# A change to a kernel

A Trainium2 kernel in Tile for eight cores. Each change is traced through the code before it is run; then its result is given, and at the end why.

## The inputs

From the reference program:

~~~python
kernel_name = 'mk_audio_tower_d2_tok_audfeat4096_r4_3700bc'
~~~

The reference program's inputs, by name, type and shape, before any split over the cores:

~~~text
x: bfloat16 [16, 64, 2048]
L0_tok_conv_in_w: bfloat16 [128, 64, 7]
L0_tok_dw_w: bfloat16 [128, 1, 5]
L0_tok_dw_b: bfloat16 [128]
L0_tok_pw_w: bfloat16 [128, 128, 1]
L0_tok_gn1_w: bfloat16 [128]
L0_tok_gn1_b: bfloat16 [128]
L0_tok_gn2_w: bfloat16 [128]
L0_tok_gn2_b: bfloat16 [128]
L0_attn_Wq: bfloat16 [4096, 1024]
L0_attn_Wk: bfloat16 [1024, 1024]
L0_attn_Wv: bfloat16 [1024, 1024]
L0_attn_Wo: bfloat16 [1024, 4096]
L0_ffn_route_w: bfloat16 [8, 1024]
L0_ffn_A: bfloat16 [8, 16, 1024]
L0_ffn_Bw: bfloat16 [8, 1024, 16]
L1_ffn_W: bfloat16 [1024, 1024]
L1_ffn_b: bfloat16 [1024]
L1_ffn_Wq: bfloat16 [256, 1024]
L1_ffn_Wk: bfloat16 [256, 1024]
L1_ffn_A: bfloat16 [8, 16, 1024]
L1_ffn_Bm: bfloat16 [8, 1024, 16]
~~~

## The kernel

This version passes the check below.

~~~python
import contextlib
import ml_dtypes
import numpy as np
import concourse.bass as bass
import concourse.tile as tile
from concourse import mybir
from concourse.libnrt import PhysicalAddress, get_dma_mask_from_physical, logical_to_physical_core_id
F32 = mybir.dt.float32
BF = mybir.dt.bfloat16
I32 = mybir.dt.int32
U32 = mybir.dt.uint32
ALU = mybir.AluOpType
ACT = mybir.ActivationFunctionType
AX = mybir.AxisListType
GROUPS = [list(range(8))]
ALL = ("core_a", "core_b", "hbm")
EPS = 1e-5
RSQRT_MAGIC = 520030195.48
RSQRT_C0 = (0.5 * 0.5 ** (1.0 / 3.0)) ** (1.0 / 3.0)
D = 1024
def input_shard_spec():
    return {
        "x": (ALL, None, None),
        "L0_attn_Wq": (ALL, None),
        "L0_attn_Wk": (ALL, None),
        "L0_attn_Wv": (ALL, None),
        "L0_attn_Wo": (None, ALL),
        "L0_ffn_A": (ALL, None, None),
        "L0_ffn_Bw": (None, ALL, None),
        "L1_ffn_W": (ALL, None),
        "L1_ffn_Wq": (ALL, None),
        "L1_ffn_Wk": (ALL, None),
        "L1_ffn_A": (ALL, None, None),
        "L1_ffn_Bm": (None, ALL, None),
    }
def _consts():
    bf = ml_dtypes.bfloat16
    t = np.arange(128, dtype=np.float64)
    inv = 1.0 / 500000.0 ** (np.arange(0, 128, 2, dtype=np.float64) / 128)
    ang = np.concatenate([inv, inv])[:, None] * t[None, :]
    cos, sin = np.cos(ang) * 128.0 ** -0.25, np.sin(ang) * 128.0 ** -0.25
    sgn = np.where(np.arange(128) < 64, 1.0, -1.0)[:, None]
    sq = np.concatenate([np.eye(128), cos, sin, sin * sgn], axis=1)
    n = np.arange(512)
    even, odd = np.arange(0, 512, 2), np.arange(1, 512, 2)
    cols = []
    for f in (even, odd):
        th = 2 * np.pi * ((n[:, None] * f[None, :]) % D) / D
        fc, fs = np.cos(th), np.sin(th)
        if f[0] == 0:
            fc[:, 0] = (-1.0) ** n
        cols += [fc, fs]
    fwd = np.concatenate(cols, axis=1).reshape(4, 128, D).transpose(1, 0, 2).reshape(128, 4 * D)
    lag = np.arange(1, 513)
    f = np.concatenate([even, odd])
    inv_c = np.cos(2 * np.pi * ((f[:, None] * lag[None, :]) % D) / D) * (2.0 / D)
    inv_c[0] = (-1.0) ** lag / D
    inv_c = inv_c.reshape(4, 128, 512).transpose(1, 0, 2).reshape(128, 2048)
    return sq.astype(bf), fwd.astype(bf), inv_c.astype(bf)
def kernel(tc, ins, outs):
    nc = tc.nc
    out = outs[0]
    sq_np, fwd_np, inv_np = _consts()
    sq_d = nc.inline_tensor(sq_np, name="c_sq")
    fwd_d = nc.inline_tensor(fwd_np, name="c_fwd")
    inv_d = nc.inline_tensor(inv_np, name="c_inv")
    zd = [nc.dram_tensor(f"zd{b}", [128 * 2048, 1], BF) for b in range(2)]
    with (
        tc.sbuf_pool(name="const", bufs=1) as cp,
        tc.sbuf_pool(name="big", bufs=1) as big,
        tc.sbuf_pool(name="src", bufs=1) as sp,
        tc.sbuf_pool(name="keep", bufs=1) as kp,
        tc.sbuf_pool(name="small", bufs=4) as sm,
        tc.psum_pool(name="ps", bufs=6) as pm,
        tc.psum_pool(name="pt", bufs=2) as pt,
    ):
        def psum():
            return pm.tile([128, 512], F32, name="m", tag="m")
        def psum_t():
            return pt.tile([128, 1024], BF, name="t", tag="t")
        def rsqrt_steps(z, v, neg_var=False):
            ve = sm.tile([128, 1], F32, name="ve")
            t = sm.tile([128, 1], F32, name="tt")
            if neg_var:
                nc.vector.tensor_scalar(ve[:], v, 0.0, EPS, ALU.min, ALU.subtract)
            else:
                nc.vector.tensor_scalar(ve[:], v, -1.0, EPS, ALU.mult, ALU.subtract)
            yield
            nc.vector.tensor_scalar(z[:].bitcast(I32), ve[:].bitcast(I32), -0.5, RSQRT_MAGIC, ALU.mult, ALU.add)
            yield
            c = RSQRT_C0
            for _ in range(2):
                nc.vector.scalar_tensor_tensor(t[:], z[:], ve[:], z[:], ALU.mult, ALU.mult)
                yield
                nc.vector.scalar_tensor_tensor(z[:], t[:], 3.0 * c * c, z[:], ALU.add, ALU.mult)
                yield
                c = 2.0 * c ** 3
        def rsqrt(v, neg_var=False):
            z = sm.tile([128, 1], F32, name="z")
            run(rsqrt_steps(z, v, neg_var))
            return z
        def stats(chunks):
            st = sm.tile([128, 4, 6], F32, name="st")
            for i, c in enumerate(chunks):
                nc.vector.bn_stats(st[:, i, :], c)
            mv = sm.tile([128, 2], F32, name="mv")
            nc.vector.bn_aggr(mv[:], st[:, : len(chunks), :].rearrange("p a b -> p (a b)"))
            return mv
        def run(*gens):
            live = list(gens)
            while live:
                live = [g for g in live if next(g, live) is not live]
        def transpose8(xn, dst3):
            for half in range(2):
                p = psum_t()
                for k in range(4):
                    c = half * 512 + k * 128
                    nc.tensor.transpose(p[:, k * 128:(k + 1) * 128], xn[:, c:c + 128], ident)
                copy = nc.scalar.copy if half else nc.vector.tensor_copy
                copy(dst3[:, half * 4:half * 4 + 4, :], p[:, 0:512].rearrange("p (k t) -> p k t", k=4))
        x2t = kp.tile([128, 2, 2056], BF, name="x2t", tag="x2")
        nc.vector.memset(x2t[:, :, 0:4], 0.0)
        nc.vector.memset(x2t[:, :, 2048:2056], 0.0)
        warm = cp.tile([1, 2], F32, name="warm")
        nc.vector.memset(warm[:], 0.0)
        wz = kp.tile([128, 512], BF, name="wz", tag="pe", bufs=3)
        nc.gpsimd.memset(wz[:], 0.0)
        csq = cp.tile([128, 512], BF, name="csq")
        nc.sync.dma_start(csq[:, 0:128], sq_d[:, 0:128])
        wc = kp.tile([128, 64, 7], BF, name="wc", tag="qb", bufs=2)
        nc.scalar.dma_start(wc[:], ins["L0_tok_conv_in_w"][:, :, :])
        nc.sync.dma_start(x2t[0:64, 0, 3:2051], ins["x"][0, :, :])
        nc.scalar.dma_start(x2t[64:128, 0, 2:2050], ins["x"][0, :, :])
        pw = kp.tile([128, 128], BF, name="pw")
        nc.scalar.dma_start(pw[:], ins["L0_tok_pw_w"][:, :, 0])
        kvraw = kp.tile([128, 2, 1024], BF, name="kvraw", tag="v")
        nc.sync.dma_start(kvraw[:, 0, :], ins["L0_attn_Wk"][:, :])
        nc.scalar.dma_start(kvraw[:, 1, :], ins["L0_attn_Wv"][:, :])
        nc.sync.dma_start(x2t[0:64, 1, 3:2051], ins["x"][1, :, :])
        nc.scalar.dma_start(x2t[64:128, 1, 2:2050], ins["x"][1, :, :])
        nc.sync.dma_start(csq[:, 128:512], sq_d[:, 128:512])
        ident = csq[:, 0:128]
        cosT = csq[:, 128:256]
        sinT = csq[:, 256:384]
        sinS = csq[:, 384:512]
        dww = cp.tile([128, 5], BF, name="dww")
        nc.gpsimd.dma_start(dww[:], ins["L0_tok_dw_w"][:, 0, :])
        prm = cp.tile([128, 5], BF, name="prm")
        for i, nm in enumerate(["dw_b", "gn1_w", "gn1_b", "gn2_w", "gn2_b"]):
            nc.gpsimd.dma_start(prm[:, i:i + 1], ins[f"L0_tok_{nm}"][:].rearrange("(p o) -> p o", o=1))
        oT0 = sp.tile([128, 8192 // 2], BF, name="oT0", tag="oT0")
        qraw = oT0[:].rearrange("p (a f) -> p a f", a=4)
        for i in range(2):
            nc.sync.dma_start(qraw[:, 2 * i:2 * i + 2, :], ins["L0_attn_Wq"][i * 256:(i + 1) * 256, :].rearrange("(a p) f -> p a f", p=128))
        bw_raw = kp.tile([128, 2, 8, 16], BF, name="bw_raw")
        for i, nm in enumerate(["L0_ffn_Bw", "L1_ffn_Bm"]):
            nc.scalar.dma_start(bw_raw[:, i, :, :], ins[nm].rearrange("e o r -> o e r"))
        wraw = kp.tile([128, 1024], BF, name="wraw", tag="xn", bufs=2)
        nc.sync.dma_start(wraw[:], ins["L1_ffn_W"][:, :])
        fraw = kp.tile([128, 1024], BF, name="fraw", tag="xn", bufs=2)
        nc.gpsimd.dma_start(fraw[0:32, :], ins["L1_ffn_Wq"][:, :])
        nc.gpsimd.dma_start(fraw[32:64, :], ins["L1_ffn_Wk"][:, :])
        nc.gpsimd.dma_start(fraw[64:80, :], ins["L1_ffn_A"][0, :, :])
        nc.gpsimd.dma_start(fraw[80:96, :], ins["L0_ffn_A"][0, :, :])
        rw_raw = kp.tile([64, 128], BF, name="rw_raw")
        nc.scalar.dma_start(rw_raw[:], ins["L0_ffn_route_w"].rearrange("e (k p) -> (e k) p", p=128))
        prf = cp.tile([128, 5], F32, name="prf")
        ones = cp.tile([128, 128], F32, name="ones")
        nc.vector.memset(ones[:], 1.0 / 128.0)
        iota8 = cp.tile([128, 8], F32, name="iota8")
        nc.gpsimd.iota(iota8[:], pattern=[[1, 8]], base=0, channel_multiplier=0, allow_small_or_imprecise_dtypes=True)
        rowoff = cp.tile([128, 2], F32, name="rowoff")
        nc.gpsimd.iota(rowoff[:], pattern=[[1022, 2]], base=1, channel_multiplier=2048, allow_small_or_imprecise_dtypes=True)
        nc.gpsimd.tensor_copy(prf[:], prm[:])
        mA = big.tile([128, 6, 8, 128], BF, name="mA", tag="O0")
        mKV = mA[:, 0:2]
        mQ = mA[:, 2:6]
        mO = sp.tile([128, 4, 1024], BF, name="mO", tag="mO")
        mL = sp.tile([128, 2048], BF, name="mL", tag="mL")
        def wtrans(dst, raw, evac=None):
            p = psum_t()
            for k in range(8):
                nc.tensor.transpose(p[:, k * 128:(k + 1) * 128], raw(k), ident)
            done = lambda evac: evac(dst, p[:].rearrange("p (k o) -> p k o", k=8))
            return done(evac) if evac else done
        def sends(items):
            with tc.collective(replica_groups=GROUPS, shared_outs=[d for d, _ in items], sems=len(items)) as cc:
                incs = [
                    cc.remote_dma_broadcast_einops(d, s, remote_sem=sem, repeat="R p f -> S p R f")
                    for (d, s), sem in zip(items, cc.sems)
                ]
                for (d, _), sem, inc in zip(items, cc.sems, incs):
                    cc.wait_inc(sem, inc, acquire=[d])
        eKV = big.tile([128, 8, 2048], BF, name="eKV", tag="KV")
        eQ = [big.tile([128, 8, 2048], BF, name=f"eQ{i}", tag=f"Q{i}") for i in range(2)]
        eO = [None, None]
        def group_affine(mv, gamma, beta, s, bb, bias=None, idle=0):
            if bias is not None:
                nc.vector.tensor_tensor(mv[:, 0:1], mv[:, 0:1], bias, ALU.add)
                yield
            nc.vector.scalar_tensor_tensor(mv[:, 1:2], mv[:, 0:1], mv[:, 0:1], mv[:, 1:2], ALU.mult, ALU.add)
            p = psum_t()[:].bitcast(F32)
            for _ in range(idle):
                nc.tensor.matmul(p[:, 256:512], wz[:, 0:128], wz[:, 0:256], start=True, stop=True)
            nc.tensor.matmul(p[:, 0:2], ones[:], mv[:], start=True, stop=True)
            yield
            tot = sm.tile([128, 2], F32, name="tot")
            nc.vector.tensor_copy(tot[:], p[:, 0:2])
            yield
            var = sm.tile([128, 1], F32, name="var")
            nc.vector.scalar_tensor_tensor(var[:], tot[:, 0:1], tot[:, 0:1], tot[:, 1:2], ALU.mult, ALU.subtract)
            shift = sm.tile([128, 1], F32, name="shift")
            if bias is not None:
                nc.vector.tensor_tensor(shift[:], bias, tot[:, 0:1], ALU.subtract)
            else:
                nc.vector.tensor_scalar(shift[:], tot[:, 0:1], -1.0, None, ALU.mult)
            yield
            r = sm.tile([128, 1], F32, name="z")
            steps = rsqrt_steps(r, var[:], neg_var=True)
            next(steps)
            nc.vector.tensor_tensor(shift[:], shift[:], gamma, ALU.mult)
            yield
            yield from steps
            nc.vector.tensor_tensor(s[:], r[:], gamma, ALU.mult)
            nc.vector.scalar_tensor_tensor(bb[:], shift[:], r[:], beta, ALU.mult, ALU.add)
        h = [None, None]
        def conv1_mm(b, c, p):
            for m in range(4):
                nc.tensor.matmul(p[:], wcT[:, m, :], x2t[:, b, c * 512 + 2 * m:c * 512 + 2 * m + 512], start=(m == 0), stop=(m == 3))
        def affine_tiles():
            return sm.tile([128, 1], F32, name="gs"), sm.tile([128, 1], F32, name="gb")
        def conv1_gn(mv, s, bb):
            return group_affine(mv, prf[:, 1:2], prf[:, 2:3], s, bb)
        def conv1_pad(b):
            g = kp.tile([128, 2, 1028], BF, name=f"g{b}", tag=f"g{b}")
            nc.vector.memset(g[:, :, 0:1], 0.0)
            nc.vector.memset(g[:, :, 1025:1028], 0.0)
            return g
        def conv1_act(g, pc, s, bb, cs):
            for c in cs:
                nc.scalar.activation(
                    g[:, :, 256 * c + 1:256 * c + 257], pc[c][:].rearrange("p (t r) -> p r t", r=2),
                    ACT.Gelu, bias=bb[:], scale=s[:])
        def conv2_mm(g, c, p):
            for k in range(5):
                o = c * 512 + k // 2
                nc.tensor.matmul(p[:], w2[:, k, :], g[:, k % 2, o:o + 512], start=(k == 0), stop=(k == 4))
        def warmup(n):
            p = psum_t()[:].bitcast(F32)
            for _ in range(n):
                nc.tensor.matmul(p[:], wz[:, 0:128], wz[:], start=True, stop=True)
        def bn(st, i, p):
            nc.vector.bn_stats(st[:, i, :], p[:])
        def bn_sum(st, n):
            mv = sm.tile([128, 2], F32, name="mv")
            nc.vector.bn_aggr(mv[:], st[:, 0:n, :].rearrange("p a b -> p (a b)"))
            return mv
        def conv2_gn(mv, s, bb, idle=0):
            return group_affine(mv, prf[:, 3:4], prf[:, 4:5], s, bb, cbias[:], idle)
        def conv2_act(b, pc, s, bb):
            h[b] = kp.tile([128, 1024], F32, name=f"h{b}", tag=f"h{b}")
            for c in range(2):
                nc.scalar.activation(h[b][:, c * 512:(c + 1) * 512], pc[c][:], ACT.Gelu, bias=bb[:], scale=s[:])
        def norm(b, xn):
            mv = stats([h[b][:, 0:512], h[b][:, 512:1024]])
            yield
            r = sm.tile([128, 1], F32, name="z")
            yield from rsqrt_steps(r, mv[:, 1:2])
            for c in range(2):
                cols = slice(c * 512, (c + 1) * 512)
                nc.vector.tensor_scalar(xn[:, cols], h[b][:, cols], mv[:, 0:1], r[:], ALU.subtract, ALU.mult)
        def qtrans(a, evac):
            wtrans(mQ[:, a], lambda k: qraw[:, a, k * 128:(k + 1) * 128], evac)
        def otrans(i, evac):
            wtrans(mO[:, i, :].rearrange("p (k o) -> p k o", k=8), lambda k: oraw[:, k, i * 128:(i + 1) * 128], evac)
        dve, act = nc.vector.tensor_copy, nc.scalar.copy
        PE_ORDER = {mybir.EngineType.PE}
        ORDERED = {mybir.EngineType.PE, mybir.EngineType.Activation, mybir.EngineType.DVE}
        kvv = eKV[:].rearrange("p r (a k d) -> p r a k d", a=2, k=8)
        def rope_parts(p):
            qb = kp.tile([128, 512], BF, name="qb", tag="qb", bufs=2)
            nc.scalar.copy(qb[:], p[:])
            qc = kp.tile([128, 512], BF, name="qc", bufs=4)
            qs = kp.tile([128, 512], BF, name="qs", bufs=4)
            q3 = qb[:].rearrange("p (a t) -> p a t", a=4)
            nc.vector.tensor_tensor(qc[:].rearrange("p (a t) -> p a t", a=4), q3, cosT.unsqueeze(1).to_broadcast([128, 4, 128]), ALU.mult)
            nc.vector.tensor_tensor(qs[:].rearrange("p (a t) -> p a t", a=4), q3, sinT.unsqueeze(1).to_broadcast([128, 4, 128]), ALU.mult)
            return qc, qs
        def kproj_mm(p, b, j, heads):
            for i in heads:
                for k in range(8):
                    nc.tensor.matmul(p[:, i * 128:(i + 1) * 128], kvv[:, 4 * j + i, 0, k, :], xnT[:, k, b * 128:(b + 1) * 128], start=(k == 0), stop=(k == 7))
        def kproj_out(p):
            kb = kp.tile([128, 4, 128], BF, name="kb", tag="qb", bufs=2)
            nc.scalar.copy(kb[:], p[:].rearrange("p (a t) -> p a t", a=4))
            return kb
        def kproj(b, j):
            p = psum()
            kproj_mm(p, b, j, range(4))
            return kproj_out(p)
        def krope(b, j, kb):
            kc = kp.tile([128, 4, 128], BF, name="kc", tag="qc", bufs=4)
            sw = kp.tile([128, 4, 128], BF, name="sw", tag="qs", bufs=4)
            nc.vector.tensor_tensor(kc[:], kb[:], cosT.unsqueeze(1).to_broadcast([128, 4, 128]), ALU.mult)
            lo, hi = slice(0, 64), slice(64, 128)
            for src, dst in ((lo, hi), (hi, lo)):
                nc.vector.tensor_tensor(sw[dst], kb[src], sinS[src].unsqueeze(1).to_broadcast([64, 4, 128]), ALU.mult)
            ks = (slice(4 * j, 4 * j + 4), slice(b * 128, (b + 1) * 128))
            nc.vector.tensor_tensor(kr[:, ks[0], ks[1]], kc[:], sw[:], ALU.add)
            nc.scalar.copy(krr[lo, ks[0], ks[1]], kr[hi, ks[0], ks[1]])
            nc.scalar.mul(krr[hi, ks[0], ks[1]], kr[lo, ks[0], ks[1]], -1.0)
        def vproj(b, j):
            p = psum()
            for k in range(8):
                nc.tensor.matmul(p[:].rearrange("p (r d) -> p r d", r=4), xnT[:, k, b * 128:(b + 1) * 128], kvv[:, 4 * j:4 * j + 4, 1, k, :], start=(k == 0), stop=(k == 7))
            nc.scalar.copy(v[:, b, 4 * j:4 * j + 4, :], p[:].rearrange("p (r d) -> p r d", r=4))
        def qproj(n):
            i, gq = divmod(n, 2)
            qv = eQ[i // 2][:].rearrange("p r (a k d) -> p r a k d", a=2, k=8)
            parts = []
            for gp in range(2):
                p = psum()
                for j in range(2):
                    for k in range(8):
                        nc.tensor.matmul(p[:, j * 256:(j + 1) * 256], qv[:, 4 * gq + 2 * gp + j, i % 2, k, :], xnT[:, k, :], start=(k == 0), stop=(k == 7))
                parts.append(rope_parts(p))
            return parts
        def scores(n, b, parts):
            gq = n % 2
            ps = psum()
            for j in range(4):
                qc, qs = parts[j // 2]
                sl = slice((j % 2) * 256 + b * 128, (j % 2) * 256 + b * 128 + 128)
                o = ps[:, j * 128:(j + 1) * 128]
                nc.tensor.matmul(o, qc[:, sl], kr[:, 4 * gq + j, b * 128:(b + 1) * 128], start=True, stop=False)
                nc.tensor.matmul(o, qs[:, sl], krr[:, 4 * gq + j, b * 128:(b + 1) * 128], start=False, stop=True)
            nm = sm.tile([128, 4], F32, name="nm")
            nc.vector.tensor_reduce(nm[:], ps[:].rearrange("p (j t) -> p j t", j=4), axis=AX.X, op=ALU.max, negate=True)
            pe = kp.tile([128, 4, 128], BF, name="pe", tag="pe", bufs=3)
            su = sm.tile([128, 4], F32, name="su")
            for j in range(4):
                nc.scalar.activation(pe[:, j, :], ps[:, j * 128:(j + 1) * 128], ACT.Exp, bias=nm[:, j:j + 1], accum_out=su[:, j:j + 1])
            nc.vector.reciprocal(su[:], su[:])
            for j in range(4):
                nc.vector.tensor_scalar(pe[:, j, :], pe[:, j, :], su[:, j:j + 1], None, ALU.mult)
            return pe
        def ptrans(pe):
            pp = psum_t()
            for j in range(4):
                nc.tensor.transpose(pp[:, j * 128:(j + 1) * 128], pe[:, j, :], ident)
            peT = kp.tile([128, 4, 128], BF, name="peT", bufs=2)
            nc.vector.tensor_copy(peT[:], pp[:, 0:512].rearrange("p (j t) -> p j t", j=4))
            return peT
        def av(n, b, peT):
            i, gq = divmod(n, 2)
            pv = psum()
            for j in range(4):
                nc.tensor.matmul(pv[:, j * 128:(j + 1) * 128], v[:, b, 4 * gq + j, :], peT[:, j, :], start=True, stop=True)
            nc.scalar.copy(oT[b][:, i, 4 * gq:4 * gq + 4, :], pv[:].rearrange("p (j t) -> p j t", j=4))
        with tc.manual_schedule(engines=ORDERED):
            nc.scalar.activation(warm[:, 1:2], warm[:, 0:1], ACT.Gelu)
            pwarm = psum()
            for _ in range(5):
                nc.tensor.matmul(pwarm[:], wz[:, 0:128], wz[:], start=True, stop=True)
            wcp = kp.tile([128, 4, 2, 64], BF, name="wcp", tag="pe", bufs=3)
            nc.vector.memset(wcp[:, 3, 1, :], 0.0)
            wcv = wc[:].rearrange("p c k -> p k c")
            nc.vector.tensor_copy(wcp[:, 0:3, :, :], wcv[:, 0:6, :].rearrange("p (m k) c -> p m k c", k=2))
            nc.vector.tensor_copy(wcp[:, 3, 0, :], wcv[:, 6, :])
            wcT = kp.tile([128, 4, 128], BF, name="wcT", tag="pe", bufs=3)
            pwt = psum_t()
            for m in range(4):
                nc.tensor.transpose(pwt[:, m * 128:(m + 1) * 128], wcp[:, m, :, :].rearrange("p k c -> p (k c)"), ident)
            nc.vector.tensor_copy(wcT[:], pwt[:, 0:512].rearrange("p (m o) -> p m o", m=4))
            st = [[sm.tile([128, 4, 6], F32, name="st") for _ in range(2)] for _ in range(2)]
            p0 = [psum() for _ in range(4)]
            p1 = [psum() for _ in range(2)]
            for c in range(4):
                conv1_mm(0, c, p0[c])
                bn(st[0][0], c, p0[c])
            wtrans(mKV[:, 0], lambda k: kvraw[:, 0, k * 128:(k + 1) * 128], act)
            s0 = affine_tiles()
            gn = conv1_gn(bn_sum(st[0][0], 4), *s0)
            next(gn)
            wtrans(mKV[:, 1], lambda k: kvraw[:, 1, k * 128:(k + 1) * 128], act)
            pwt = psum_t()
            nc.tensor.transpose(pwt[:, 0:128], pw[:], ident)
            pwT = kp.tile([128, 128], BF, name="pwT")
            act(pwT[:], pwt[:, 0:128])
            w2 = kp.tile([128, 5, 128], BF, name="w2")
            for k in range(5):
                nc.gpsimd.tensor_scalar(w2[:, k, :], pwT[:], dww[:, k:k + 1], 1.0, ALU.mult, ALU.mult)
            for c in range(2):
                conv1_mm(1, c, p1[c])
            pcb = psum_t()[:].bitcast(F32)
            nc.tensor.matmul(pcb[:, 0:1], pwT[:], prm[:, 0:1], start=True, stop=True)
            cbias = cp.tile([128, 1], F32, name="cbias")
            act(cbias[:], pcb[:, 0:1])
            run(gn)
            g0, g1 = conv1_pad(0), conv1_pad(1)
            conv1_act(g0, p0, *s0, range(4))
            qtrans(0, act)
            qtrans(1, act)
            for c in range(2):
                bn(st[1][0], c, p1[c])
            q0 = [psum() for _ in range(2)]
            p1 += [psum() for _ in range(2)]
            for c in range(2):
                conv2_mm(g0, c, q0[c])
                bn(st[0][1], c, q0[c])
            qtrans(2, act)
            t0 = affine_tiles()
            gn = conv2_gn(bn_sum(st[0][1], 2), *t0, idle=4)
            next(gn)
            next(gn)
            for c in (2, 3):
                conv1_mm(1, c, p1[c])
            oraw = kp.tile([128, 8, 512], BF, name="oraw", tag="x2")
            for j in range(2):
                nc.sync.dma_start(oraw[:, 4 * j:4 * j + 4, :], ins["L0_attn_Wo"][j * 512:(j + 1) * 512, :].rearrange("(c p) d -> p c d", p=128))
            run(gn)
            for c in (2, 3):
                bn(st[1][0], c, p1[c])
            conv2_act(0, q0, *t0)
            qtrans(3, act)
            sends([(eKV[:], mKV.rearrange("p a k d -> p (a k d)"))] + [
                (eQ[i][:], mQ[:, 2 * i:2 * i + 2].rearrange("p a k d -> p (a k d)")) for i in range(2)])
            warmup(4)
            s1 = affine_tiles()
            gn = conv1_gn(bn_sum(st[1][0], 4), *s1)
            wtrans(mL[:, 0:1024].rearrange("p (k o) -> p k o", k=8), lambda k: wraw[:, k * 128:(k + 1) * 128], act)
            xn0 = kp.tile([128, 1024], BF, name="xn", tag="xn", bufs=2)
            nrm = norm(0, xn0)
            next(gn)
            next(nrm)
            warmup(9)
            run(nrm, gn)
            conv1_act(g1, p1, *s1, (0,))
            xnT = kp.tile([128, 8, 256], BF, name="xnT", tag="xnT")
            transpose8(xn0[:], xnT[:, :, 0:128])
            conv1_act(g1, p1, *s1, (1, 2, 3))
            kr = kp.tile([128, 8, 256], BF, name="kr", tag="g0")
            krr = kp.tile([128, 8, 256], BF, name="krr", tag="g1")
            v = kp.tile([128, 2, 8, 128], BF, name="v", tag="v")
            pk = psum()
            kproj_mm(pk, 0, 0, (0, 1))
            q1 = [psum() for _ in range(2)]
            for c in range(2):
                conv2_mm(g1, c, q1[c])
                bn(st[1][1], c, q1[c])
            kproj_mm(pk, 0, 0, (2, 3))
            kk = kproj_out(pk)
            t1 = affine_tiles()
            gn = conv2_gn(bn_sum(st[1][1], 2), *t1)
            pwt = psum_t()
            for k in range(8):
                nc.tensor.transpose(pwt[:, k * 96:(k + 1) * 96], fraw[0:96, k * 128:(k + 1) * 128], ident[0:96, 0:96])
            next(gn)
            next(gn)
            act(mL[:, 1024:1792], pwt[:, 0:768])
            kk2 = kproj(0, 1)
            run(gn)
            vproj(0, 0)
            conv2_act(1, q1, *t1)
            otrans(0, act)
            vproj(0, 1)
            nc.scalar.activation(warm[:, 1:2], warm[:, 0:1], ACT.Exp)
            xn1 = kp.tile([128, 1024], BF, name="xn", tag="xn", bufs=2)
            run(norm(1, xn1))
            transpose8(xn1[:], xnT[:, :, 128:256])
            krope(0, 0, kk)
            krope(0, 1, kk2)
        with tc.manual_schedule(engines=PE_ORDER):
            k10 = kproj(1, 0)
            otrans(1, act)
            k11 = kproj(1, 1)
            krope(1, 0, k10)
            otrans(2, dve)
            otrans(3, act)
            krope(1, 1, k11)
            eO[0] = big.tile([128, 8, 2048], BF, name="eO0", tag="O0")
            sends([(eO[0][:], mO[:, 0:2].rearrange("p a d -> p (a d)"))])
            parts = qproj(0)
            pwt = psum_t()
            for i in range(2):
                nc.tensor.transpose(pwt[:, i * 128:(i + 1) * 128], bw_raw[:, i, :, :].rearrange("p e r -> p (e r)"), ident)
            nc.tensor.transpose(pwt[:, 256:320], rw_raw[:], ident[0:64, 0:64])
            act(mL[:, 1792:2048], pwt[:, 0:256])
            rT = cp.tile([128, 8, 8], BF, name="rT")
            act(rT[:], pwt[:, 256:320].rearrange("p (e k) -> p e k", e=8))
            for j in range(2):
                vproj(1, j)
            oT1 = kp.tile([128, 4, 8, 128], BF, name="oT1", tag="x2")
            oTa = sp.tile([128, 4, 8, 128], BF, name="oTa", tag="oT0")
            oT = [oTa, oT1]
            peT = None
            for n in range(8):
                pes = [scores(n, b, parts) for b in range(2)]
                if n < 7:
                    parts = qproj(n + 1)
                if peT:
                    av(n - 1, 0, peT[0])
                p0 = ptrans(pes[0])
                if peT:
                    av(n - 1, 1, peT[1])
                peT = [p0, ptrans(pes[1])]
            for b in range(2):
                av(7, b, peT[b])
        eO[1] = big.tile([128, 8, 2048], BF, name="eO1", tag="KV")
        sends([(eO[1][:], mO[:, 2:4].rearrange("p a d -> p (a d)"))])
        eL = big.tile([128, 8, 2048], BF, name="eL", tag="Q0")
        sends([(eL[:], mL[:])])
        tbl = big.tile([128, 16, 1024], BF, name="tbl", tag="Q1")
        brow = kp.tile([128, 1024], BF, name="brow", tag="xnT")
        nc.sync.dma_start(brow[:], ins["L1_ffn_b"][:].rearrange("(o d) -> o d", o=1).to_broadcast([128, 1024]))
        nc.sync.dma_start(tbl[:, 0:4, :], fwd_d[:, :].rearrange("p (k f) -> p k f", k=4))
        nc.sync.dma_start(tbl[:, 4:6, :], inv_d[:, :].rearrange("p (k f) -> p k f", k=2))
        itab = tbl[:, 4:6, :].rearrange("p a (j f) -> p (a j) f", j=2)
        lbf = tbl[:, 6, :].rearrange("p (a f) -> p a f", a=2)
        pats0 = tbl[:, 7:12, :]
        zrow = [tbl[:, 12 + b, :] for b in range(2)]
        junk = [tbl[:, 14 + b, :] for b in range(2)]
        lw = eL[:, :, 0:1024].rearrange("p r (k o) -> p r k o", k=8)
        lx = eL[:, :, 1024:1792].rearrange("p r (k o) -> p r k o", k=8)
        lb0 = eL[:, :, 1792:1920]
        lb1 = eL[:, :, 1920:2048]
        def oproj(b, acc):
            for c in range(2):
                p = psum()
                for i in range(4):
                    ov = eO[i // 2][:].rearrange("p r (a d) -> p r a d", a=2)
                    for g in range(8):
                        nc.tensor.matmul(p[:], oT[b][:, i, g, :], ov[:, g, i % 2, c * 512:(c + 1) * 512], start=(i == 0 and g == 0), stop=(i == 3 and g == 7))
                        if g % 4 == 3 and (i, g) != (3, 7):
                            yield 0.86, 0.0
                add_h(b, c, p, acc)
                yield 0.86, 0.0
        def add_h(b, c, p, acc):
            hs = h[b][:, c * 512:(c + 1) * 512]
            nc.vector.scalar_tensor_tensor(hs, p[:], 1.0, hs, ALU.mult, ALU.add, accum_out=acc[:, c:c + 1])
        def sums():
            return sm.tile([128, 2], F32, name="acc")
        def center(b, acc, xc):
            negm = sm.tile([128, 1], F32, name="negm")
            nc.vector.tensor_scalar(negm[:], acc[:, 0:1], acc[:, 1:2], -1.0 / D, ALU.add, ALU.mult)
            nc.vector.tensor_scalar(xc[:, 0:512], h[b][:, 0:512], negm[:], None, ALU.add)
            nc.scalar.activation(xc[:, 512:1024], h[b][:, 512:1024], ACT.Identity, bias=negm[:])
            return negm
        def square_sum(b, x, bias=0.0):
            ss = sm.tile([128, 1], F32, name="ss")
            nc.scalar.activation(junk[b], x, ACT.Square, bias=bias, accum_out=ss[:])
            return ss
        def inv_var(ss, scale=1.0):
            r2 = sm.tile([128, 1], F32, name="r2")
            nc.vector.tensor_scalar(r2[:], ss[:], 1.0 / (D * scale), EPS / scale, ALU.mult, ALU.add)
            nc.vector.reciprocal(r2[:], r2[:])
            return r2
        def inv_std(ss):
            ve = sm.tile([128, 1], F32, name="var")
            nc.vector.tensor_scalar(ve[:], ss[:], -1.0 / D, None, ALU.mult)
            return rsqrt(ve[:], neg_var=True)
        def experts_T(wh):
            hT = kp.tile([128, 128], BF, name="hT", tag="peT", bufs=2)
            p = psum_t()
            nc.tensor.transpose(p[:, 0:128], wh, ident)
            nc.vector.tensor_copy(hT[:], p[:, 0:128])
            return hT
        def late(b, acc):
            xc = kp.tile([128, 1024], BF, name="xc", tag="xn", bufs=2)
            negm = center(b, acc, xc)
            xt2 = kp.tile([128, 2, 8, 128], BF, name=f"xt{b}", tag=f"g{b}")
            xt, ab = xt2[:, 0], xt2[:, 1].rearrange("p (a k) t -> p a (k t)", a=2)
            for half in range(2):
                p = psum_t()
                for k in range(4):
                    c = half * 512 + k * 128
                    nc.tensor.transpose(p[:, k * 128:(k + 1) * 128], xc[:, c:c + 128], ident)
                cp_ = nc.scalar.copy if half else nc.vector.tensor_copy
                cp_(xt[:, half * 4:half * 4 + 4, :], p[:, 0:512].rearrange("p (k t) -> p k t", k=4))
            ss = square_sum(b, h[b][:], negm[:])
            yield 0.5, 1.2
            p = psum()
            for k in range(8):
                nc.tensor.matmul(p[:, 128:136], xt[:, k, :], rT[:, :, k], start=(k == 0), stop=(k == 7))
            for k in range(8):
                nc.tensor.matmul(p[:, 0:128].rearrange("p (r e) -> p r e", r=8), xt[:, k, :], lx[:, :, k, 80:96], start=(k == 0), stop=(k == 7))
            for i, op in enumerate((ALU.add, ALU.subtract)):
                nc.gpsimd.tensor_tensor(ab[:, i, :], xt[:, 0:4, :].rearrange("p k t -> p (k t)"), xt[:, 4:8, :].rearrange("p k t -> p (k t)"), op)
            r2 = inv_var(ss)
            m8 = sm.tile([128, 8], F32, name="m8")
            i8 = sm.tile([128, 8], U32, name="i8")
            nc.vector.max(m8[:], p[:, 128:136])
            nc.vector.max_index(i8[:], m8[:], p[:, 128:136])
            tw = sm.tile([128, 1], F32, name="tw")
            nc.vector.tensor_tensor(tw[:], m8[:, 0:1], r2[:], ALU.mult)
            hot = sm.tile([128, 8], F32, name="hot")
            nc.vector.tensor_tensor(hot[:], iota8[:], i8[:, 0:1].to_broadcast([128, 8]), ALU.is_equal)
            wh = kp.tile([128, 8, 16], BF, name="wh", tag="qc", bufs=4)
            nc.vector.scalar_tensor_tensor(wh[:], p[:, 0:128].rearrange("p (e r) -> p e r", e=8), tw[:], hot[:].unsqueeze(2).to_broadcast([128, 8, 16]), ALU.mult, ALU.mult)
            yield 1.3, 1.5
            hT = experts_T(wh[:].rearrange("p e r -> p (e r)"))
            yield 0.1, 0.4
            z = zrow[b]
            zrows = zd[b][:, :].rearrange("(p n) o -> p (n o)", p=128).rearrange("p (a f) -> p a f", a=2)
            def fold(i):
                p = psum()
                for k in range(4):
                    nc.tensor.matmul(p[:, k * 128:(k + 1) * 128], lbf[:, i, k * 128:(k + 1) * 128], hT[:], start=True, stop=True)
                nc.vector.tensor_tensor(ab[:, i, :], ab[:, i, :], p[:], ALU.add)
            fold(0)
            for c in range(2):
                cols = slice(c * 512, (c + 1) * 512)
                p = psum()
                nc.tensor.matmul(p[:], ident, xc[:, cols], start=True, stop=False)
                nc.tensor.matmul(p[:].rearrange("p (r o) -> p r o", r=4), hT[:], lb0[:, 4 * c:4 * c + 4, :], start=False, stop=True)
                nc.scalar.copy(z[:, cols], p[:])
                nc.scalar.dma_start(zrows[:, :, cols], z[:, cols].unsqueeze(1).to_broadcast([128, 2, 512]))
                if not c:
                    fold(1)
            p = psum()
            nc.tensor.matmul(p[:, 0:1], hT[:], lbm[:], start=True, stop=True)
            mean = cp.tile([128, 1], F32, name=f"mean{b}")
            nc.vector.tensor_tensor(mean[:], p[:, 0:1], negm[:], ALU.subtract)
            yield 1.6, 0.0
            pw2 = kp.tile([128, 512], BF, name="pw2", tag="qs", bufs=4)
            for i in range(2):
                p = psum()
                for j in range(4):
                    f0 = i * 512 + j * 128
                    for k in range(4):
                        nc.tensor.matmul(p[:, j * 128:(j + 1) * 128], tbl[:, k, f0:f0 + 128], ab[:, i, k * 128:(k + 1) * 128], start=(k == 0), stop=(k == 3))
                sq = sqt[:, b, i, :]
                nc.scalar.square(sq, p[:])
                nc.vector.tensor_tensor(pw2[:, i * 256:(i + 1) * 256], sq[:, 0:256], sq[:, 256:512], ALU.add)
                yield 1.05, 1.1 * i
            ss = square_sum(b, z)
            p = psum()
            for j in range(4):
                nc.tensor.matmul(p[:], pw2[:, j * 128:(j + 1) * 128], itab[:, j, :], start=(j == 0), stop=(j == 3))
            m8 = sm.tile([128, 8], F32, name="m8")
            i8 = sm.tile([128, 8], U32, name="i8")
            nc.vector.max(m8[:], p[:, 0:511])
            nc.vector.max_index(i8[:], m8[:], p[:, 0:511])
            io = sm.tile([128, 6], U32, name="io")
            iop = io[:].rearrange("p (k s) -> p k s", s=2)
            nc.vector.tensor_scalar(iop[:, 0:2, 0], i8[:, 0:2], rowoff[:, 0:1], None, ALU.add)
            nc.vector.tensor_scalar(iop[:, 0:2, 1], i8[:, 0:2], -1.0, rowoff[:, 1:2], ALU.mult, ALU.add)
            pat = pats[b]
            for k in range(4):
                nc.gpsimd.indirect_dma_start(pat[:, k, :], None, zd[b][:, :], bass.IndirectOffsetOnAxis(ap=io[:, k:k + 1], axis=0))
            far = sm.tile([128, 2], F32, name="far")
            nc.vector.tensor_scalar(far[:, 0:1], i8[:, 2:3], -1.0, 511.0, ALU.mult, ALU.add)
            nc.vector.tensor_copy(far[:, 1:2], p[:, 511:512])
            nc.vector.scalar_tensor_tensor(far[:, 0:1], far[:, 1:2], m8[:, 2:3], far[:, 0:1], ALU.is_gt, ALU.mult)
            nc.vector.tensor_scalar(io[:, 4:5], i8[:, 2:3], far[:, 0:1], rowoff[:, 0:1], ALU.add, ALU.add)
            nc.gpsimd.indirect_dma_start(pat[:, 4, :], None, zd[b][:, :], bass.IndirectOffsetOnAxis(ap=io[:, 4:5], axis=0))
            r2 = inv_var(ss)
            r = inv_std(ss)
            v = sm.tile([128, 6], F32, name="v6")
            nc.vector.tensor_copy(v[:, 0:1], ss[:])
            nc.vector.tensor_copy(v[:, 1:5].rearrange("p (k s) -> p k s", s=2), m8[:, 0:2].unsqueeze(2).to_broadcast([128, 2, 2]))
            nc.vector.tensor_tensor(v[:, 5:6], m8[:, 2:3], far[:, 1:2], ALU.max)
            nm = sm.tile([128, 1], F32, name="nm1")
            nc.vector.tensor_reduce(nm[:], v[:], axis=AX.X, op=ALU.max, negate=True)
            nc.vector.tensor_tensor(nm[:], nm[:], r2[:], ALU.mult)
            ew = sm.tile([128, 6], F32, name="ew")
            sw = sm.tile([128, 1], F32, name="sw")
            nc.scalar.activation(ew[:], v[:], ACT.Exp, bias=nm[:], scale=r2[:], accum_out=sw[:])
            nc.vector.reciprocal(sw[:], sw[:])
            nc.vector.tensor_tensor(sw[:], sw[:], r[:], ALU.mult)
            nc.vector.tensor_scalar(ew[:], ew[:], sw[:], None, ALU.mult)
            nc.vector.tensor_scalar(ew[:, 0:1], ew[:, 0:1], 1.0, None, ALU.add)
            dg = dgt[:, b]
            for k in range(6):
                nc.vector.tensor_scalar(dg[:, k, :], ident, ew[:, k:k + 1], None, ALU.mult)
            yield 1.1, 5.2
            pT = [psum() for _ in range(2)]
            for k in range(6):
                src = pat[:, k - 1, :] if k else z
                for d in range(8):
                    nc.tensor.matmul(pT[d // 4][:, (d % 4) * 128:(d % 4 + 1) * 128], src[:, d * 128:(d + 1) * 128], dg[:, k, :], start=(k == 0 and d % 4 == 0), stop=(k == 5), skip_group_check=True)
                if k < 5:
                    yield 0.53, 0.45 * (k > 0)
            for half in range(2):
                cp_ = nc.scalar.copy if half else nc.vector.tensor_copy
                cp_(xt[:, half * 4:half * 4 + 4, :], pT[half][:].rearrange("p (k t) -> p k t", k=4))
            yield 0.53, 0.8
            p = psum_t()
            for k in range(8):
                nc.tensor.transpose(p[:, k * 128:(k + 1) * 128], xt[:, k, :], ident)
            ss = square_sum(b, p[:])
            nc.vector.scalar_tensor_tensor(h[b][:], p[:], mean[:], brow[:], ALU.add, ALU.add)
            yield 0.53, 0.0
            p = psum()
            for k in range(8):
                nc.tensor.matmul(p[:].rearrange("p (r o) -> p r o", r=8), xt[:, k, :], lx[:, :, k, 0:64], start=(k == 0), stop=(k == 7))
                if k == 3:
                    yield 1.05, 0.0
            p3 = p[:].rearrange("p (r a o) -> p r a o", r=8, a=2)
            q = kp.tile([128, 8, 32], F32, name="q", tag="qb", bufs=2)
            nc.scalar.copy(q[:], p3[:, :, 0, :])
            nc.vector.tensor_tensor(q[:], q[:], p3[:, :, 1, :], ALU.mult)
            s = sm.tile([128, 8], F32, name="s8")
            nc.vector.tensor_reduce(s[:], q[:], axis=AX.X, op=ALU.add)
            nm = sm.tile([128, 1], F32, name="nm1")
            nc.vector.tensor_reduce(nm[:], s[:], axis=AX.X, op=ALU.max, negate=True)
            r2 = inv_var(ss, 1.0 / float(np.sqrt(32.0)))
            nc.vector.tensor_tensor(nm[:], nm[:], r2[:], ALU.mult)
            su = sm.tile([128, 1], F32, name="su1")
            nc.scalar.activation(s[:], s[:], ACT.Exp, bias=nm[:], scale=r2[:], accum_out=su[:])
            nc.vector.reciprocal(su[:], su[:])
            pa = psum()
            for k in range(8):
                nc.tensor.matmul(pa[:, 0:128].rearrange("p (r o) -> p r o", r=8), xt[:, k, :], lx[:, :, k, 64:80], start=(k == 0), stop=(k == 7))
            wh = kp.tile([128, 8, 16], BF, name="wh", tag="qc", bufs=4)
            nc.vector.scalar_tensor_tensor(wh[:], pa[:, 0:128].rearrange("p (e r) -> p e r", e=8), su[:], s[:].unsqueeze(2).to_broadcast([128, 8, 16]), ALU.mult, ALU.mult)
            r = inv_std(ss)
            yield 1.6, 0.0
            pw_ = [psum() for _ in range(2)]
            pv = [t[:].rearrange("p (r o) -> p r o", r=4) for t in pw_]
            def dense(c, ks):
                for k in ks:
                    nc.tensor.matmul(pv[c], xt[:, k, :], lw[:, 4 * c:4 * c + 4, k, :], start=(k == 0), stop=False)
            def finish(c):
                nc.tensor.matmul(pv[c], hT[:], lb1[:, 4 * c:4 * c + 4, :], start=False, stop=True)
                nc.vector.scalar_tensor_tensor(obt[:, b, c, :], pw_[c][:], r[:], h[b][:, c * 512:(c + 1) * 512], ALU.mult, ALU.add)
            dense(0, range(4))
            yield 1.05, 0.0
            dense(0, range(4, 8))
            yield 1.05, 0.0
            hT = experts_T(wh[:].rearrange("p e r -> p (e r)"))
            dense(1, range(2))
            finish(0)
            yield 0.9, 0.0
            dense(1, range(2, 4))
            yield 0.5, 0.0
            dense(1, range(4, 8))
            finish(1)
            yield 1.3, 0.0
        ov = out[:, :, :].rearrange("(r two) s d -> two s r d", two=2)
        def send_out(cc, b):
            for arm in tc.SwitchCoreId([mybir.EngineType.Pool, mybir.EngineType.SP], n=128):
                me = arm.logical % 8
                ids = [logical_to_physical_core_id(arm.logical - me + r, 0) for r in range(8)]
                masks = [get_dma_mask_from_physical(i, ids[0]) for i in ids]
                root = PhysicalAddress.from_phys(ids[0])
                if not me:
                    cc.wait_entry_barrier(synchronizes=[ogt[:]])
                for c in range(2):
                    cols = slice(c * 512, (c + 1) * 512)
                    if me:
                        cc.remote_dma(ogt[:, b, c, me, :], obt[:, b, c, :], remote_sem=cc.sems[2 * b + c], local_sem=None,
                                      pid=root.pnc, routing_id=root.rid, dma_engine_mask=masks[me])
                    else:
                        nc.sync.dma_start(ov[b][:, 0, cols], obt[:, b, c, :])
                        cc.wait_inc(cc.sems[2 * b + c], sum(bin(m).count("1") for m in masks[1:]), acquire=[ogt[:, b, c]])
                        nc.sync.dma_start(ov[b][:, 1:8, cols], ogt[:, b, c, 1:8])
        with contextlib.ExitStack() as stack:
            stack.enter_context(tc.manual_schedule(engines=PE_ORDER))
            acc = [sums() for _ in range(2)]
            for _ in oproj(0, acc[0]):
                pass
            sqt = sp.tile([128, 2, 2, 512], F32, name="sqt", tag="mO")
            dgt = sp.tile([128, 2, 7, 128], BF, name="dgt", tag="mL")
            obt = kp.tile([128, 2, 2, 512], BF, name="obt", tag="v")
            lbs = sm.tile([128, 1], F32, name="lbs")
            nc.vector.tensor_reduce(lbs[:], lb0, axis=AX.XY, op=ALU.add)
            lbm = cp.tile([128, 1], BF, name="lbm")
            nc.vector.tensor_scalar(lbm[:], lbs[:], 1.0 / D, None, ALU.mult)
            nc.vector.tensor_scalar(lb0, lb0, lbm[:], None, ALU.subtract)
            for i, op in enumerate((ALU.add, ALU.subtract)):
                nc.gpsimd.tensor_tensor(lbf[:, i, :].rearrange("p (r o) -> p r o", r=4), lb0[:, 0:4, :], lb0[:, 4:8, :], op)
            o1, l0, l1 = oproj(1, acc[1]), late(0, acc[0]), late(1, acc[1])
            now, live, pats, done_o = 0.0, {"l0": 2.2}, [pats0], False
            gens = {"l0": l0, "l1": l1}
            steps, ended = {"l0": 0, "l1": 0}, []
            while live or not done_o:
                ready = [k for k in ("l1", "l0") if k in live and live[k] <= now]
                if not ready and not done_o:
                    st = next(o1, None)
                    if st is None:
                        done_o = True
                        live["l1"] = now + 2.2
                        pats.append(big.tile([128, 5, 1024], BF, name="pats", tag="O0"))
                        ogt = big.tile([128, 2, 2, 8, 512], BF, name="ogt", tag="KV")
                        cc = stack.enter_context(tc.collective(replica_groups=GROUPS, shared_outs=[ogt[:]], sems=4))
                    else:
                        now += st[0]
                    continue
                k = ready[0] if ready else min(live, key=live.get)
                now = max(now, live[k])
                st = next(gens[k], None)
                if st is None:
                    del live[k]
                    ended.append(int(k[1]))
                else:
                    now += st[0]
                    live[k] = now + st[1]
                    steps[k] += 1
                if ended and (steps["l1"] > 6 or "l1" not in live):
                    for e in ended:
                        if not e:
                            seen = sm.tile([1, 2], BF, name="seen")
                            nc.sync.dma_start(seen[:], pats[1][0:1, 4, 0:2])
                        send_out(cc, e)
                    ended = []
~~~

## The check

Each version is built for the chip and then run in the instruction-level simulator with its race detector on. The run must end, and the outputs must be finite and agree with the reference within bounds. A version can fail by a data race, a semaphore race, a deadlock, NaN or inf, wrong values, a read of memory that it has not written, or a refusal by the build. The simulator fills memory that was never written with NaN and refuses most reads of bytes that still belong to an earlier tile. Tile gives a tile its slot at its first write; tiles of one tag take their slots in the order in which the code first writes them, while other ready work may be reordered; a deadlock over slots is found when the kernel is built. The race detector takes semaphore waits and drains, with what follows from them, as order. Queue order serves between TensorE's matmuls and transposes, except in the row-tile case below; on another engine it does not order a compute instruction's write after an earlier compute instruction's read, whatever the distance. It also counts as data races, when nothing orders them, two engines on one PSUM bank and 32-partition quadrant, reads included; two matmuls from different row tiles of one tiling mode into one bank and quadrant; and two Pool instructions in which different Q7 cores both read or both write the same 16 partitions, the cores being counted from each operand's start partition. A wait on an engine's compute instruction covers its earlier compute instructions. Most reads of SBUF or PSUM bytes last written under another tensor's name are refused, padding included.

## Change 1, to the kernel above

~~~diff
--- before.py
+++ after.py
@@ -110,13 +110,13 @@
             live = list(gens)
             while live:
                 live = [g for g in live if next(g, live) is not live]
-        def transpose8(xn, dst3):
+        def transpose8(xn, dst3, both=False):
             for half in range(2):
                 p = psum_t()
                 for k in range(4):
                     c = half * 512 + k * 128
                     nc.tensor.transpose(p[:, k * 128:(k + 1) * 128], xn[:, c:c + 128], ident)
-                copy = nc.scalar.copy if half else nc.vector.tensor_copy
+                copy = nc.scalar.copy if half and not both else nc.vector.tensor_copy
                 copy(dst3[:, half * 4:half * 4 + 4, :], p[:, 0:512].rearrange("p (k t) -> p k t", k=4))
         x2t = kp.tile([128, 2, 2056], BF, name="x2t", tag="x2")
         nc.vector.memset(x2t[:, :, 0:4], 0.0)
@@ -172,7 +172,8 @@
         rowoff = cp.tile([128, 2], F32, name="rowoff")
         nc.gpsimd.iota(rowoff[:], pattern=[[1022, 2]], base=1, channel_multiplier=2048, allow_small_or_imprecise_dtypes=True)
         nc.gpsimd.tensor_copy(prf[:], prm[:])
-        mA = big.tile([128, 6, 8, 128], BF, name="mA", tag="O0")
+        mA = big.tile([128, 10, 8, 128], BF, name="mA", tag="O0")
+        oraw = mA[:, 6:10].rearrange("p a k o -> p (a k o)").rearrange("p (c d) -> p c d", c=8)
         mKV = mA[:, 0:2]
         mQ = mA[:, 2:6]
         mO = sp.tile([128, 4, 1024], BF, name="mO", tag="mO")
@@ -392,17 +393,20 @@
                 nc.gpsimd.tensor_scalar(w2[:, k, :], pwT[:], dww[:, k:k + 1], 1.0, ALU.mult, ALU.mult)
             for c in range(2):
                 conv1_mm(1, c, p1[c])
+            run(gn)
+            g0, g1 = conv1_pad(0), conv1_pad(1)
+            conv1_act(g0, p0, *s0, range(4))
             pcb = psum_t()[:].bitcast(F32)
             nc.tensor.matmul(pcb[:, 0:1], pwT[:], prm[:, 0:1], start=True, stop=True)
             cbias = cp.tile([128, 1], F32, name="cbias")
             act(cbias[:], pcb[:, 0:1])
-            run(gn)
-            g0, g1 = conv1_pad(0), conv1_pad(1)
-            conv1_act(g0, p0, *s0, range(4))
             qtrans(0, act)
             qtrans(1, act)
             for c in range(2):
                 bn(st[1][0], c, p1[c])
+            nc.vector.memset(oraw[:, :, 0:1], 0.0)
+            for j in range(2):
+                nc.sync.dma_start(oraw[:, 4 * j:4 * j + 4, :], ins["L0_attn_Wo"][j * 512:(j + 1) * 512, :].rearrange("(c p) d -> p c d", p=128))
             q0 = [psum() for _ in range(2)]
             p1 += [psum() for _ in range(2)]
             for c in range(2):
@@ -415,16 +419,11 @@
             next(gn)
             for c in (2, 3):
                 conv1_mm(1, c, p1[c])
-            oraw = kp.tile([128, 8, 512], BF, name="oraw", tag="x2")
-            for j in range(2):
-                nc.sync.dma_start(oraw[:, 4 * j:4 * j + 4, :], ins["L0_attn_Wo"][j * 512:(j + 1) * 512, :].rearrange("(c p) d -> p c d", p=128))
             run(gn)
             for c in (2, 3):
                 bn(st[1][0], c, p1[c])
             conv2_act(0, q0, *t0)
-            qtrans(3, act)
-            sends([(eKV[:], mKV.rearrange("p a k d -> p (a k d)"))] + [
-                (eQ[i][:], mQ[:, 2 * i:2 * i + 2].rearrange("p a k d -> p (a k d)")) for i in range(2)])
+            sends([(eKV[:], mKV.rearrange("p a k d -> p (a k d)")), (eQ[0][:], mQ[:, 0:2].rearrange("p a k d -> p (a k d)"))])
             warmup(4)
             s1 = affine_tiles()
             gn = conv1_gn(bn_sum(st[1][0], 4), *s1)
@@ -437,13 +436,15 @@
             run(nrm, gn)
             conv1_act(g1, p1, *s1, (0,))
             xnT = kp.tile([128, 8, 256], BF, name="xnT", tag="xnT")
-            transpose8(xn0[:], xnT[:, :, 0:128])
+            transpose8(xn0[:], xnT[:, :, 0:128], both=True)
+            otrans(0, dve)
             conv1_act(g1, p1, *s1, (1, 2, 3))
             kr = kp.tile([128, 8, 256], BF, name="kr", tag="g0")
             krr = kp.tile([128, 8, 256], BF, name="krr", tag="g1")
             v = kp.tile([128, 2, 8, 128], BF, name="v", tag="v")
             pk = psum()
             kproj_mm(pk, 0, 0, (0, 1))
+            otrans(1, dve)
             q1 = [psum() for _ in range(2)]
             for c in range(2):
                 conv2_mm(g1, c, q1[c])
@@ -452,17 +453,19 @@
             kk = kproj_out(pk)
             t1 = affine_tiles()
             gn = conv2_gn(bn_sum(st[1][1], 2), *t1)
+            qtrans(3, act)
+            sends([(eQ[1][:], mQ[:, 2:4].rearrange("p a k d -> p (a k d)"))])
+            next(gn)
+            next(gn)
+            kk2 = kproj(0, 1)
+            run(gn)
+            conv2_act(1, q1, *t1)
             pwt = psum_t()
             for k in range(8):
                 nc.tensor.transpose(pwt[:, k * 96:(k + 1) * 96], fraw[0:96, k * 128:(k + 1) * 128], ident[0:96, 0:96])
-            next(gn)
-            next(gn)
+            vproj(0, 0)
+            otrans(2, act)
             act(mL[:, 1024:1792], pwt[:, 0:768])
-            kk2 = kproj(0, 1)
-            run(gn)
-            vproj(0, 0)
-            conv2_act(1, q1, *t1)
-            otrans(0, act)
             vproj(0, 1)
             nc.scalar.activation(warm[:, 1:2], warm[:, 0:1], ACT.Exp)
             xn1 = kp.tile([128, 1024], BF, name="xn", tag="xn", bufs=2)
@@ -472,10 +475,8 @@
             krope(0, 1, kk2)
         with tc.manual_schedule(engines=PE_ORDER):
             k10 = kproj(1, 0)
-            otrans(1, act)
             k11 = kproj(1, 1)
             krope(1, 0, k10)
-            otrans(2, dve)
             otrans(3, act)
             krope(1, 1, k11)
             eO[0] = big.tile([128, 8, 2048], BF, name="eO0", tag="O0")
~~~

### Trace

1. The hunks, in order.
- `transpose8` gains `both`, which puts both evacuations on the Vector engine.
- `mA` goes from 6 to 10 blocks (tag "O0"), and `oraw` becomes a view of `mA[:, 6:10]`.
- `run(gn)`, `conv1_pad` and `conv1_act(g0, ...)` move ahead of the `pcb` matmul (tag "t") and `cbias`. A memset of `oraw[:, :, 0:1]` is added, followed by the two Wo loads.
- The old `oraw` (tag "x2") and `qtrans(3, act)` are removed, and the first `sends` drops from three items to two.
- `transpose8(xn0)` uses `both=True`. `otrans(0, dve)` and `otrans(1, dve)` are inserted.
- `qtrans(3, act)` and a `sends` of `eQ[1]` are inserted after `conv2_gn` is created. The `fraw` transposes, `conv2_act(1)`, `vproj(0, 0)` and `otrans(2, act)` are reordered.
- `otrans(1)` and `otrans(2)` leave the second block.

2. Space and shape. `mA` is now 10·8·128·2 = 20480 bytes per partition. Tag "O0" also holds `eO0` of 8·2048·2 = 32768 bytes, and a slot is sized to its largest tile, so nothing grows. Tag "x2" still holds `x2t` at 2·2056·2 = 8224 bytes. The view has 4·8·128 = 4096 elements, split as c=8 by d=512, and each partition's run is contiguous. `oraw[:, 4 * j:4 * j + 4, :]` covers c 0–3 and then 4–7, so both loads together write every byte of blocks 6–9 under the name `mA`. `otrans` reads `oraw[:, k, i*128:(i+1)*128]`, a [128,128] operand with partitions from dim 0. Closed.

3. The new memset. `nc.vector.memset(oraw[:, :, 0:1], 0.0)` writes 8 single bf16 elements in SBUF, which is legal for the Vector engine. Could the zero land after the loads? The memset is traced first and the loads overlap it in the same tile, so Tile orders that write-after-write pair with a semaphore. Column 0 of each c is then overwritten with weights. Could it harm `mKV` or `mQ`? Blocks 0–5 and 6–9 share no bytes.

4. Normalisation moved earlier. `next(gn)` has already issued its `ones` matmul into a "t" tile, and the tile's reader `tot` follows in `run(gn)`. Formerly that tile was held across mKV1, pw and `pcb`; now it is held only across the first two. With two slots, mKV1 and pw take turns in the other one, each evacuated by ScalarE before the next writer needs it. `pcb` then follows the release of the held tile. Its operands `pwT` and `prm` come earlier. Could `cbias` be read unwritten? Its reader is the first step of `conv2_gn(bn_sum(st[0][1], 2), ...)`, traced after `act(cbias[:], pcb[:, 0:1])`. That ScalarE copy waits only on PE work already issued and on the four gelus. The gelus need `p0` and also `s0`, which `run(gn)` produces. Closed.

5. "m" banks. `p0` takes four and `p1` two, which makes six. `q0` and the other two `p1` tiles need the `p0` banks, freed by `conv1_act(g0, ...)`, which still precedes them. Next come `pk` and `q1`. `q0` is freed by `conv2_act(0)` and `p1` by `conv1_act(g1, ...)`, both traced earlier. With `pk` freed by `kproj_out`, the live tiles around `kk2` are `q1` (2) and `kproj` (1). Then `conv2_act(1)` frees `q1` ahead of `vproj(0, 0)`. Six are enough.

6. "t" banks in the reordered stretch, where PE, ScalarE and VectorE all run in code order.
- `transpose8(xn0)` uses two tiles, both copied by DVE. `otrans(0, dve)` takes a third once the first copy is done, and nothing the copies wait on comes later.
- `otrans(1, dve)` is copied on DVE before the `bn` of `q1`. Its transposes precede `conv2_mm(g1, ...)` on PE, so there is no cycle.
- `qtrans(3, act)` is evacuated behind `kproj_out` on ScalarE, whose matmuls are earlier on PE.
- The second `next(gn)` puts its `p` in one slot, read by `tot` in `run(gn)`.
- The `fraw` tile `pwt` follows and is held over `vproj(0, 0)` and `otrans(2, act)`. Is a third tile wanted then? `otrans(2)` takes the second slot, since the `conv2_gn` tile was freed by `tot`. ScalarE's order is the v copy, the otrans2 copy, then `act(mL[:, 1024:1792], ...)`. None of these waits on a later PE instruction.
- `transpose8(xn1)` comes after both are evacuated. No cycle.

7. Does PE stall for ever on Wo? `otrans(0, dve)` needs the loads. They wait on the memset, which sits on DVE before the `bn` of `q0` and well before this copy. The old wait on the release of `x2t` is gone with the old tile. `oT1` is now simply the next tile of "x2" after `x2t`, and `x2t`'s last readers are the `conv1_mm(1, 2..3)` calls. Closed.

8. The split collective. The first `sends` needs mKV and mQ[0:2], evacuated by ScalarE before it. The second needs mQ[2] from `qtrans(2, act)` and mQ[3] from `qtrans(3, act)`. Can the cores wait on each other? PE reaches `qtrans(3)` only after `kproj_mm(pk, ...)`, which needs `eKV` from all cores. That arrives through the first collective, which depends on nothing in the second. Every core issues the two in the same order. The source `mQ[:, 2:4]` flattens to 2·8·128 = 2048 elements, matching eQ1's 2048. `eQ[1]` is first read by `qproj` at n=4, after its `cc.wait_inc(..., acquire=[d])`. Each collective takes its own `cc.sems` (two, then one), as the eO and eL sends do. How the semaphores are recycled is not printed, and no printed line conflicts.

9. Reuse of slot "O0". `eO[0]` replaces `mA`, whose last accesses are the eQ1 send and `otrans(3, act)`. Both are traced before `eO[0]`'s `sends`, and the release includes them as accesses of `mA`. That release waits on nothing that needs `eO[0]`: its reader `oproj` comes much later. The remote writes into `eO[0]` are guarded by its being listed in `shared_outs`; the collective's internals are not printed.

10. Other names. `mO[:, 0:2]` is filled by `otrans` 0 and 1 before the first eO send, and `mO[:, 2:4]` by `otrans` 2 and 3 before the second. `sqt` reuses tag "mO" later. `mL` columns 1024–1791 are still written once. Does `xn1` (tag "xn", two slots) fit? `wraw` gave its slot to `xn0`, and `fraw` is free after the `pwt` transposes, which precede `norm(1, xn1)`. Tag "qb" has `kk` and `kk2`, both freed by `krope(0, ...)` before `k10` and `k11` need them. `kr` and `krr` over g0 and g1 are first written in `krope`, after both `conv2_mm` calls. The `sm` tiles keep their order per tag.

11. Arithmetic. The evacuations are plain copies whichever engine does them, and VectorE may read bf16 from PSUM; the Trainium skill's PSUM page allows reads of any dtype. `gn` still completes before each activation that uses its scale and bias. No value changes.

12. Weighing. No fault was found. The riskiest new access is the `oraw` view inside `mA`, whose slot later receives `eO0`. It is closed by `otrans(3, act)` and the eQ1 `sends` both standing before `eO[0]`'s `sends`. The next risk is "t" held by `pwt` across `otrans(2, act)`, closed by `run(gn)` standing before it. The forecast is a pass, with the unseen collective internals as the remaining doubt.

Verdict before the run: it passes the check (chance of passing: 86 in 100).

### Result

The version passed the check.

## Why change 1 passed

A near version read memory that it had not written, or went out of bounds:

~~~text
concourse.bass_interp.WorkerFailure: Worker process crashed during simulation: 1 (exit code 1), 2 (exit code 1), 3 (exit code 1), 4 (exit code 1), 5 (exit code 1), 6 (exit code 1), 7 (exit code 1), 8 (exit code 1)
Worker 1 raised RuntimeError: Attempt to read data for sbuf tensor eKV_170 (id: 27) accessed memory that's uninitialized
(The other workers' errors are in this exception's `raised`, and on stderr.)
~~~

From that version to this one:

~~~diff
--- before.py
+++ after.py
@@ -424,4 +424,5 @@
                 bn(st[1][0], c, p1[c])
             conv2_act(0, q0, *t0)
+            sends([(eKV[:], mKV.rearrange("p a k d -> p (a k d)")), (eQ[0][:], mQ[:, 0:2].rearrange("p a k d -> p (a k d)"))])
             warmup(4)
             s1 = affine_tiles()
@@ -454,6 +455,5 @@
             gn = conv2_gn(bn_sum(st[1][1], 2), *t1)
             qtrans(3, act)
-            sends([(eKV[:], mKV.rearrange("p a k d -> p (a k d)"))] + [
-                (eQ[i][:], mQ[:, 2 * i:2 * i + 2].rearrange("p a k d -> p (a k d)")) for i in range(2)])
+            sends([(eQ[1][:], mQ[:, 2:4].rearrange("p a k d -> p (a k d)"))])
             next(gn)
             next(gn)
~~~

The place that could most easily break is the order between the gather of `eKV` and its first reader. `kproj_mm(pk, 0, 0, (0, 1))` reads `kvv`, a view of `eKV`, and in code order it stands before `qtrans(3, act)`. Change 1 moves `qtrans(3, act)` below that reader. The gather can stay above it only because it was split: `sends([(eKV[:], ...), (eQ[0][:], ...)])` stands right after `conv2_act(0, q0, *t0)`, and only `sends([(eQ[1][:], ...)])` follows `qtrans(3, act)`.

The near version kept all three items in one call below `qtrans(3, act)`. Its message names the read: `sbuf tensor eKV_170` "accessed memory that's uninitialized". It does not name the instruction, but in that version only the two `kproj_mm(pk, ...)` calls read `eKV` above the gather, and the call for heads 0 and 1 comes first on the PE.

The deciding rule is that `cc.wait_inc`, as called here, holds no engine by itself: it makes this core's later accesses of the buffers in `acquire=` wait, not those traced before it. A read traced before the call does not wait for the data, and in the near version it finds unwritten bytes.

The early call needs only blocks 0 to 3 of `mA`, all filled before it by the `mKV` transposes and `qtrans` 0 and 1. `eQ[1]` is first read by `qproj(4)`, in the second block.

On a chip. No chip run of this version is shown, and a pass in the simulator leaves that open.

The trace in hindsight. The forecast was right. Step 8 decided it: PE reaches `qtrans(3, act)` only after `kproj_mm(pk, ...)`, which needs `eKV`, and that data comes from the first collective. It asked this as a mutual wait; the near version shows the same order failing as an unwritten read. Step 12 ranked the `oraw` view as the riskiest access and did not name the `eKV` order.

The counts hold: 2048 elements for `mQ[:, 2:4]`, first use of `eQ[1]` at n=4, and two slots of tag "t" through the reordered stretch.

Steps 8 and 9 left the semaphore recycling and the internals of the collective open as not printed; the pass settles them for the simulator only.

To carry over. When one collective is split or moved past the step that fills its last source, check for each destination that the call announcing its wait still stands, in code order, before that destination's first reader.
